# Residual block with hexagonal, deformable and dynamic depthwise convolutions

A Trainium2 kernel in raw Bass, and a series of changes to it. Each change is traced through the code, then its result is given.

The kernel processes four pairs of images, two images' 64 channels filling the 128 partitions, and keeps the activations of all pairs in `x`. For each pair a group norm and a hexagonal convolution are added back into `x`. A second norm then feeds the offset convolution and a deformable convolution: the tensor engine forms the samples of each line from row tables and weight tiles (`dense`), a gather path on the GpSimd engine (`far_rows`) handles far offsets, and `mix` sums the taps into `ein`. A pooled branch produces depthwise kernels, and a final stage mixes and writes the output. Up to that stage each engine walks its own unrolled step list, and counted semaphores such as `normed`, `conv0_done`, `x2_added` and `slow_in` order them.

## The inputs

The reference program's inputs, by name, type and shape:

~~~text
x: float32 [8, 64, 64, 64]
L0_conv_weight: float32 [64, 64, 7]
L0_conv_bias: float32 [64]
L1_conv_w_offset: float32 [18, 64, 3, 3]
L1_conv_b_offset: float32 [18]
L1_conv_w_mask: float32 [9, 64, 3, 3]
L1_conv_b_mask: float32 [9]
L1_conv_weight: float32 [64, 64, 3, 3]
L2_conv_w1: float32 [64, 64]
L2_conv_b1: float32 [64]
L2_conv_w2: float32 [576, 64]
L2_conv_b2: float32 [576]
L3_conv_gamma: float32 [64]
L3_conv_beta: float32 [64]
L3_conv_w_lbp: float32 [64, 64, 3, 3]
L3_conv_w_1x1: float32 [64, 64, 1, 1]
L3_conv_b_1x1: float32 [64]
~~~

## The kernel

This version passes the check below. Parts that the changes do not touch are left out, as marked.

~~~python
from contextlib import ExitStack
import concourse.bass as bass
from concourse import mybir
F32 = mybir.dt.float32
I32 = mybir.dt.int32
ALU = mybir.AluOpType
ACT = mybir.ActivationFunctionType
BATCH, CH, H, W = 8, 64, 64, 64
PAIRS = BATCH // 2
PIX = H * W
CHUNK = 512
ROWS = CHUNK // W
CHUNKS = PIX // CHUNK
TAPS = 9
PITCH = W + 2
PADH = H + 2
TILE = 128
HEX = [(dq, dr) for dq in range(-1, 2) for dr in range(-1, 2) if abs(dq + dr) <= 1]
ORDER = (6, 7, 8, 3, 4, 5, 0, 1, 2)
STEPS = H + 2
TOTAL = PAIRS * STEPS
GROUP = 4
GROUPS = H // GROUP
BLOCKS = GROUPS + 1
RING = 12
VROWS = 8
VTAP = (VROWS + 1) * W
VROW3 = 3 * VTAP - W
HALF = W // 2
REACH2 = 9.0
OFFP = 32
NCO = 2 * TAPS * 3 * W
TABROWS = PADH * PITCH
EPS = 1e-5
ROUND = 12582912.0
DW_VECTOR = 5
NSTAT = 10
FIN_STEPS = 22
GX, RP, QN, C1, C2, E1, E2 = range(7)
FLAG_COL = 40
def centre(s):
    return s - 1
def tap_range(s):
    y = centre(s)
    return 3 * max(0, 1 - y), 3 * min(2, H - y) + 3
def terms(s):
    y = centre(s)
    every = [(GX, 0, y), (RP, 1, y), (QN, 1, y - 3), (C1, 2, y - 1), (C2, 2, y - 2), (E1, 2, y + 1), (E2, 2, y + 2)]
    low, high = (0, -1, -1), (H - 1, H - 1, H)
    return [(buf, t, row) for buf, t, row in every if low[t] <= row <= high[t]]
def block_of(t, row):
    return (row + (t > 0)) // GROUP
def slot_of(q, t, row):
    at = row + (t > 0)
    return (q * BLOCKS + at // GROUP) % 3 * GROUP + at % GROUP
def last_step(q, j, tables):
    used = [s for s in range(STEPS) for _, t, row in terms(s) if t in tables and block_of(t, row) == j]
    return q * STEPS + max(used) if used else None
def before_block(q, j, tables):
    n = q * BLOCKS + j - 3
    return last_step(n // BLOCKS, n % BLOCKS, tables) if n >= 0 else None
def load_step(q, j):
    old = before_block(q, j, (0,))
    at = q * STEPS + 4 * j - 8
    return at if old is None else max(at, old + 1)
def diff_step(q, j):
    old = before_block(q, j, (1, 2))
    at = q * STEPS + 4 * j - 5
    return at if old is None else max(at, old + 1)
def every(s, first, pitch, count):
    at = s - first
    return at // pitch if at >= 0 and at % pitch == 0 and at // pitch < count else None
def spans(first, n):
    out = []
    while n:
        k = min(n, RING - first % RING)
        out.append((first % RING, k))
        first, n = first + k, n - k
    return out
S_NORM0, S_CONV0, S_X1, S_STAT1, S_NORM1, S_TURN, S_TAIL = 7, 9, 11, 34, 37, 38, 3
S_DW, DW_PITCH, DW_TAPS = 8, 5, ((0, 2), (2, 4), (4, 6), (6, 9))
S_LAST3 = 63
def hex_tap(row, col):
    return HEX.index((1 - row, 1 - col))
def build(nc, x_in, w0_in, b0_in, woff_in, boff_in, wd_in, w1_in, b1_in, w2_in, b2_in, gamma_in, beta_in,
          w3_in, w11_in, b11_in, ident_in, gmat_in, cmat_in, lane_in, xbase_in, ybase_in, out):
    with ExitStack() as ctx:
        def sb(name, shape, dt=F32):
            return ctx.enter_context(nc.sbuf_tensor(name, shape, dt))
        def bank(name, n=1):
            return ctx.enter_context(nc.psum_tensor(name, [128, n * CHUNK], F32))
        def sem(name):
            return ctx.enter_context(nc.semaphore(name))
# ... lines 94 to 97 left out
        S_AT, T_AT = 0, 15 * TAPS * W
        CB_AT = T_AT + 3 * RING * 128
        VAL_AT = CB_AT + 3 * 3 * 3 * 3 * W
        ARENA = VAL_AT + 3 * VROW3
# ... lines 102 to 122 left out
        b11 = sb("b11", [128, 1])
        gamma = sb("gamma", [128, 1])
        beta = sb("beta", [128, 1])
        boff = sb("boff", [128, 1])
        b2 = sb("b2", [128, TAPS])
        eps = sb("eps", [128, 1])
        line0 = sb("line0", [128, W])
        bn = sb("bn", [128, 4, CHUNKS, 6])
        sm = sb("sm", [128, 4, 16])
        mv3 = sb("mv3", [128, 4, PAIRS])
        pooled = sb("pooled", [128, 1])
        hid = sb("hid", [128, 1])
        kern = sb("kern", [128, TAPS])
# ... lines 136 to 150 left out
        xtab = [nc.dram_tensor(f"xtab{i}", [2 * TABROWS, CH], F32, kind="Internal") for i in range(2)]
        crd = [nc.dram_tensor(f"crd{i}", [H, 2 * TAPS, 3, W], F32, kind="Internal") for i in range(2)]
        rawm = [nc.dram_tensor(f"rawm{i}", [H, 2 * TAPS, W], F32, kind="Internal") for i in range(2)]
        fval = nc.dram_tensor("fval", [128, CH], F32, kind="Internal")
# ... lines 155 to 162 left out
        bn_done = [sem(f"bn_done{k}") for k in range(4)]
        stat_step = [sem(f"stat_step{k}") for k in range(4)]
        stat_sum = [sem(f"stat_sum{k}") for k in range(4)]
        stat_sqrt = [sem(f"stat_sqrt{k}") for k in range(4)]
        normed = [sem(f"normed{k}") for k in range(3)]
        wrapped = sem("wrapped")
        line_kept = sem("line_kept")
        conv0_done = sem("conv0_done")
        x1_added = sem("x1_added")
        tab_turned = sem("tab_turned")
        tab_staged = sem("tab_staged")
        tab_sent = sem("tab_sent")
        off_conv = sem("off_conv")
# ... lines 176 to 193 left out
        e1_made = sem("e1_made")
        e2_made = sem("e2_made")
        dense_done = sem("dense_done")
        val_moved = sem("val_moved")
        far_added = sem("far_added")
        slow_step = sem("slow_step")
        slow_in = sem("slow_in")
        ein_done = sem("ein_done")
        x2_added = sem("x2_added")
        pool_done = sem("pool_done")
        hid_sum = sem("hid_sum")
        hid_done = sem("hid_done")
        kern_sum = sem("kern_sum")
# ... lines 207 to 231 left out
        vlines = arena[:, VAL_AT:ARENA].rearrange("p (i u x) -> p i u x", i=3, x=W)
        def weight_buf(kind, n):
            return sbuf[:, n % 3 if kind == GX else 1 + 2 * kind + n % 2, :, :]
        def weight_of(kind, n):
            k0, k1 = tap_range(n % STEPS)
            return weight_buf(kind, n)[:, k0:k1, :]
        def coord_of(j, n):
            k0, k1 = tap_range(n % STEPS)
            return cview[:, n % 3, k0:k1, j, :]
        def ring_rows(ring, c, tap_y, tap_x):
            return ring[:, c % 2, tap_y:tap_y + ROWS, tap_x:tap_x + W]
        def x_chunk(q, c, n=CHUNK):
            return x[:, q, c * n:(c + 1) * n]
        def x_rows(q, c, n=CHUNK):
            return x_chunk(q, c, n).rearrange("p (a b) -> p a b", b=W)
        def x_lines(q, first, n):
            return x[:, q, first * W:(first + n) * W].rearrange("p (a b) -> p a b", b=W)
# ... lines 249 to 255 left out
        SCRATCH = 2 * PADH * PITCH
        def rows_of(img, tap_y, tap_x, c, n=ROWS):
            v = img.rearrange("p (a b) -> p a b", b=PITCH)
            return v[:, c * n + tap_y:c * n + tap_y + n, tap_x:tap_x + W]
        SUMS = {0: 0, 1: 2, 2: 4, 3: 6}
        def gn_scale(k, q):
            return sm[:, k, 10:11] if k < 3 else mv3[:, 2, bass.ds(q, 1)]
        def gn_shift(k, q):
            return sm[:, k, 11:12] if k < 3 else mv3[:, 3, bass.ds(q, 1)]
        def scratch(i, n=CHUNK):
            return arena[:, SCRATCH + i * CHUNK:SCRATCH + i * CHUNK + n]
        def gbuf(c):
            return scratch(c % 2)
        def ybuf(c):
            return scratch(2 + c % 2)
        def midbuf(c):
            return scratch(4 + c % 2)
        def sdbuf(c):
            return scratch(6 + c % 2)
        MIXED = SCRATCH + 8 * CHUNK
        def mixed_rows(c):
            at = MIXED + c % 4 * 2 * ROWS * PITCH
            v = arena[:, at:at + 2 * ROWS * PITCH].rearrange("p (a b) -> p a b", b=PITCH)
            return v[:, 0:ROWS, :], v[:, ROWS:ROWS + ROWS // 2, :], v[:, ROWS + ROWS // 2:, :]
        W3MID = MIXED + 4 * 2 * ROWS * PITCH
        w3mid = arena[:, W3MID:W3MID + 6 * 128].rearrange("p (a b c) -> p a b c", a=2, b=3)
        DIAG = W3MID + 6 * 128
        assert DIAG + TAPS * TILE <= ARENA
        def diag(tap):
            return arena[:, DIAG + tap * TILE:DIAG + (tap + 1) * TILE]
# ... lines 286 to 290 left out
        passed = {e: sem(f"passed_{e}") for e in ("pool", "act", "dve", "pe")}
        def apart(eng, e):
            eng.sem_inc(passed[e], 1)
        block = ctx.enter_context(nc.Block())
        @block.sync
        def _(sp):
            for i in range(4):
                part = slice(i * PIX // 4, (i + 1) * PIX // 4)
                sp.dma_start(x[:, 0, part], x_dram[0, :, part]).then_inc(x_first[i], 16)
            for dst, src in ((gmat, gmat_in), (ident, ident_in), (cmat, cmat_in), (lane, lane_in), (xbase, xbase_in),
                             (boff, boff_in)):
# ... lines 302 to 357 left out
            def load_coords(n):
# ... lines 359 to 361 left out
                if n >= 3:
                    sp.wait_ge(qn_made, n - 2)
                    sp.wait_ge(over_made, n - 2)
                k0, k1 = tap_range(s)
                for b in range(2):
# ... lines 367 to 383 left out
            with sp.Fori(0, PAIRS) as q:
                for c in range(CHUNKS):
                    sp.wait_ge(out_done, q * CHUNKS + (c + 1))
                    sp.dma_start(out_dram[q, :, c * CHUNK:(c + 1) * CHUNK], x_chunk(q, c)).then_inc(stored, 16)
            sp.wait_ge(stored, 16 * PAIRS * CHUNKS)
        @block.gpsimd
        def _(pool):
# ... lines 391 to 397 left out
            pool.reg_mov(slow_count, 0)
            pool.reg_mov(load_count, 0)
            def settle(ins):
                ins.then_inc(slow_step, 1)
                pool.reg_add(slow_count, slow_count, 1)
                pool.wait_ge(slow_step, slow_count)
                apart(pool, "pool")
            def landed(n):
                pool.reg_add(load_count, load_count, 16 * n)
                pool.wait_ge(slow_in, load_count)
                apart(pool, "pool")
            def far_rows(q, g):
                coords, raw = crd[q % 2].ap(), rawm[q % 2].ap()
                P, F, G, L = fpos[:, :, :], fint[:, :, :], fgt[:, :, :], ffrac[:, :, :]
                with pool.Fori(0, GROUP) as r:
                    line = bass.ds(r + g * GROUP, 1)
                    for b in range(2):
                        p, k = slice(b * CH, (b + 1) * CH), slice(b * TAPS, (b + 1) * TAPS)
                        for j, src in enumerate((coords[line, k, 0, :], coords[line, k, 1, :], raw[line, k, :])):
                            pool.dma_start(fco[p, j, :], src.rearrange("y k x -> x (y k)"),
                                           allow_slow_non_contiguous=True).then_inc(slow_in, 16)
                    pool.dma_start(fyb[:, :], ybase_in[line].rearrange("y p k -> p (y k)")).then_inc(slow_in, 16)
                    landed(7)
                    m, dy = fco[:, 2, :], fco[:, 1, :]
                    settle(pool.tensor_tensor(G[:, 0, :], dy, dy, ALU.mult))
                    settle(pool.tensor_scalar(G[:, 0, :], G[:, 0, :], REACH2, None, ALU.is_ge))
                    settle(pool.tensor_tensor(m, m, G[:, 0, :], ALU.mult))
                    settle(pool.tensor_tensor(P[:, 0, :], dy, fyb[:, :], ALU.add))
                    settle(pool.tensor_scalar(P[:, 0, :], P[:, 0, :], -1.0, float(H), ALU.max, ALU.min))
                    settle(pool.tensor_scalar(P[:, 1, :], fco[:, 0, :], -1.0, float(W), ALU.max, ALU.min))
                    settle(pool.tensor_scalar(F, P, ROUND, None, ALU.add))
                    settle(pool.tensor_scalar(F, F, -ROUND, None, ALU.add))
                    settle(pool.tensor_tensor(G, F, P, ALU.subtract))
                    settle(pool.tensor_scalar(G, G, 0.0, None, ALU.is_gt))
                    settle(pool.tensor_tensor(F, F, G, ALU.subtract))
                    settle(pool.tensor_scalar(F, F, float(H - 1), None, ALU.min))
                    settle(pool.tensor_tensor(L, P, F, ALU.subtract))
                    settle(pool.tensor_scalar(G[:, 0, :], F[:, 0, :], float(PITCH), lane[:, 4:5], ALU.mult, ALU.add))
                    settle(pool.tensor_tensor(G[:, 0, :], G[:, 0, :], F[:, 1, :], ALU.add))
                    for corner, ahead in enumerate((0, 1, PITCH, PITCH + 1)):
                        settle(pool.tensor_scalar(fidx[:, :, corner], G[:, 0, :], float(ahead), None, ALU.add))
                    ly, lx, upper, lower = L[:, 0, :], L[:, 1, :], P[:, 0, :], P[:, 1, :]
                    settle(pool.tensor_tensor(lower, m, ly, ALU.mult))
                    settle(pool.tensor_tensor(upper, m, lower, ALU.subtract))
                    settle(pool.tensor_tensor(fwts[:, :, 3], lower, lx, ALU.mult))
                    settle(pool.tensor_tensor(fwts[:, :, 1], upper, lx, ALU.mult))
                    settle(pool.tensor_tensor(fwts[:, :, 2], lower, fwts[:, :, 3], ALU.subtract))
                    settle(pool.tensor_tensor(fwts[:, :, 0], upper, fwts[:, :, 1], ALU.subtract))
                    with pool.Fori(0, 3) as i, pool.Fori(0, 3) as k:
                        tap = bass.ds(i * 3 + k, 1)
                        settle(pool.tensor_copy(fone[:, :], fidx[:, tap, :].rearrange("p k c -> p (k c)")))
                        for corner in range(4):
                            pool.indirect_dma_start(
                                fgath[:, corner, :], None, xtab[q % 2].ap(),
                                bass.IndirectOffsetOnAxis(ap=fone[:, corner:corner + 1], axis=0),
                            ).then_inc(slow_in, 16)
                        landed(4)
                        share = fwts[:, tap, :].rearrange("p k c -> p (k c)").unsqueeze(2).broadcast_to([128, 4, CH])
                        settle(pool.tensor_tensor(fgath[:, :, :], fgath[:, :, :], share, ALU.mult))
                        settle(pool.tensor_tensor(fgath[:, 0:2, :], fgath[:, 0:2, :], fgath[:, 2:4, :], ALU.add))
                        settle(pool.tensor_tensor(fsum[:, :], fgath[:, 0, :], fgath[:, 1, :], ALU.add))
                        pool.dma_start(fval.ap(), fsum[:, :]).then_inc(slow_in, 16)
                        landed(1)
                        for b in range(2):
                            p = slice(b * CH, (b + 1) * CH)
                            pool.dma_start(fturn[p, :], fval.ap()[p, :].rearrange("x c -> c x"),
                                           allow_slow_non_contiguous=True).then_inc(slow_in, 16)
                        landed(2)
                        there = vlines[:, bass.ds(i, 1), bass.ds(k * (VROWS + 1) + r + g % 2 * GROUP, 1), :]\
                            .rearrange("p i u x -> p (i u x)")
                        settle(pool.tensor_tensor(there, there, fturn[:, :], ALU.add))
            def far_group(q, g, flag):
                pool.wait_ge(val_moved, q * STEPS + 4 * g + 6)
                apart(pool, "pool")
# ... lines 472 to 474 left out
                with pool.Else():
                    pool.sem_inc(far_added, 1)
            def over_weights(n):
                pool.wait_ge(over_made, n + 1)
                pool.wait_ge(gx_made, n + 1)
                for kind, made in ((E1, e1_made), (E2, e2_made)):
                    pool.tensor_tensor(weight_of(kind, n), weight_of(kind, n), weight_of(GX, n), ALU.mult)\
                        .then_inc(made, 1)
            def sub_rows(dst, src, q, j, done):
                at = (q * BLOCKS + j) % 3 * GROUP
# ... lines 485 to 501 left out
            def row_diffs(q, j):
                n = q * BLOCKS + j
                if j < GROUPS:
                    loads = sum(m % 3 == n % 3 and m % BLOCKS < GROUPS for m in range(n + 1))
                    pool.wait_ge(rows_in[n % 3], 32 * loads)
                old = before_block(q, j, (1, 2))
                if old is not None:
                    pool.wait_ge(dense_done, old + 1)
                sub_rows(1, 0, q, j, diff_made)
            def row_bends(q, j):
                pool.wait_ge(diff_made, q * BLOCKS + j + 1)
                sub_rows(2, 1, q, j, tab_made)
            def wrap(q, c):
                n = q * CHUNKS + c
                pool.wait_ge(normed[0], n + 1)
                lines = ring0[:, n % 2, :, :]
                pool.tensor_copy(lines[:, :, 0:1], lines[:, :, W:W + 1])
                pool.tensor_copy(lines[:, :, W + 1:W + 2], lines[:, :, 1:2]).then_inc(wrapped, 1)
            pool.wait_ge(borders, 16 * 16)
            flag = None
            for n in range(-STEPS, TOTAL + 3):
                q, s = n // STEPS, n % STEPS
                if 0 <= n + 1 < TOTAL:
                    over_weights(n + 1)
                for p, j in ((p, j) for p in (q, q + 1) for j in range(BLOCKS)):
                    if 0 <= p < PAIRS and diff_step(p, j) == n:
                        row_diffs(p, j)
                    if 0 <= p < PAIRS and diff_step(p, j) == n - 1:
                        row_bends(p, j)
                if q + 1 < PAIRS:
                    c = every(s, S_NORM0, 3, CHUNKS)
                    if c is not None:
                        wrap(q + 1, c)
                at = n - 6
                if at >= 0 and at % STEPS % 4 == 0 and at % STEPS < H:
                    p, g = at // STEPS, at % STEPS // 4
                    if g % 2 == 0:
                        pool.wait_ge(flag_made, p * CHUNKS + g // 2 + 1)
                        apart(pool, "pool")
                        flag = pool.value_load(far_flag[0:1, p % 2, g // 2:g // 2 + 1])
                    far_group(p, g, flag)
        @block.vector
        def _(dve):
            v = nc.vector
            def stats_chunk(k, q, c):
                ins = v.bn_stats(bn[:, k, c, :], x_chunk(q, c))
                if c == CHUNKS - 1:
                    ins.then_inc(bn_done[k], 1)
            def stats_sum(k, q):
                dve.wait_ge(bn_done[k], q + 1)
                apart(dve, "dve")
                v.bn_aggr(sm[:, k, 0:2], bn[:, k, :, :].rearrange("p a b -> p (a b)"))\
                 .then_inc(stat_step[k], 1)
            def stats_norm(k, q, part):
                s, s0 = sm[:, k, :], q * NSTAT
                step = stat_step[k]
                if part == 0:
                    dve.wait_ge(stat_sum[k], q + 1)
                    v.tensor_copy(s[:, 2:4], small[:, SUMS[k]:SUMS[k] + 2]).then_inc(step, 1)
                    dve.wait_ge(step, s0 + 2)
                    v.tensor_tensor(s[:, 4:5], s[:, 0:1], s[:, 2:3], ALU.subtract).then_inc(step, 1)
                    dve.wait_ge(step, s0 + 3)
                    v.scalar_tensor_tensor(s[:, 5:6], s[:, 4:5], s[:, 4:5], s[:, 3:4], ALU.mult, ALU.add)\
                     .then_inc(step, 1)
                else:
                    dve.wait_ge(stat_sqrt[k], q + 1)
                    v.reciprocal(s[:, 7:8], s[:, 6:7]).then_inc(step, 1)
                    v.tensor_scalar(s[:, 8:9], s[:, 5:6], EPS, -0.5, ALU.add, ALU.mult).then_inc(step, 1)
                    dve.wait_ge(step, s0 + 6)
                    v.tensor_tensor(s[:, 9:10], s[:, 7:8], s[:, 7:8], ALU.mult).then_inc(step, 1)
                    dve.wait_ge(step, s0 + 7)
                    v.tensor_scalar(s[:, 12:13], s[:, 9:10], s[:, 8:9], 1.5, ALU.mult, ALU.add).then_inc(step, 1)
                    dve.wait_ge(step, s0 + 8)
                    v.tensor_tensor(gn_scale(k, q), s[:, 7:8], s[:, 12:13], ALU.mult).then_inc(step, 1)
                    dve.wait_ge(step, s0 + 9)
                    v.scalar_tensor_tensor(gn_shift(k, q), s[:, 2:3], -1.0, gn_scale(k, q), ALU.mult, ALU.mult)\
                     .then_inc(step, 1)
            def sample_weights(n):
                dve.wait_ge(hat_made, n + 1)
                v.tensor_tensor(weight_of(GX, n), weight_of(GX, n), coord_of(2, n), ALU.mult).then_inc(gx_made, 1)
                dve.wait_ge(gx_made, n + 1)
                if n >= 2:
                    dve.wait_ge(dense_done, n - 1)
                dy, gx = coord_of(1, n), weight_of(GX, n)
                v.scalar_tensor_tensor(weight_of(RP, n), dy, 0.0, gx, ALU.max, ALU.mult).then_inc(rp_made, 1)
                v.scalar_tensor_tensor(weight_of(QN, n), dy, 0.0, gx, ALU.min, ALU.mult).then_inc(qn_made, 1)
                dve.wait_ge(qn_made, n + 1)
                v.scalar_tensor_tensor(weight_of(C1, n), gx, -1.0, weight_of(QN, n), ALU.mult, ALU.max)\
                 .then_inc(c1_made, 1)
                v.scalar_tensor_tensor(weight_of(C2, n), gx, -2.0, weight_of(QN, n), ALU.mult, ALU.max)\
                 .then_inc(c2_made, 1)
            def x1_add(q, c):
                dve.wait_ge(conv0_done, q * CHUNKS + (c + 1))
                dve.wait_ge(normed[0], q * CHUNKS + min(c + 2, CHUNKS))
                v.scalar_tensor_tensor(x_chunk(q, c), cv[:, :], b0[:, 0:1], x_chunk(q, c),
                                       ALU.add, ALU.add).then_inc(x1_added, 1)
            def x1_stats(q, c):
                dve.wait_ge(x1_added, q * CHUNKS + (c + 1))
                apart(dve, "dve")
                stats_chunk(1, q, c)
            def offsets(q, c):
# ... lines 603 to 613 left out
                dve.wait_ge(off_step, 3 * n + 1)
                v.tensor_reduce(far_max[part, :], far, mybir.AxisListType.X, ALU.max).then_inc(off_step, 1)
                v.scalar_tensor_tensor(far, far, REACH2, m, ALU.is_lt, ALU.mult).then_inc(crd_made, 1)
                dve.wait_ge(off_step, 3 * n + 2)
                if n:
                    dve.wait_ge(flag_sum, n)
                v.tensor_scalar(far_any[part, :], far_max[part, :], REACH2, None, ALU.is_ge).then_inc(off_step, 1)
            def x2_add(q, g):
                n = q * GROUPS + g
                dve.wait_ge(ein_done, n + 1)
                cols = GROUP * W
                part = x[:, q, g * cols:(g + 1) * cols]
                v.tensor_tensor(part, ein[:, g % 2 * cols:(g % 2 + 1) * cols], part, ALU.add).then_inc(x2_added, 1)
                if g % 2:
                    dve.wait_ge(x2_added, n + 1)
                    apart(dve, "dve")
                    stats_chunk(2, q, g // 2)
            def pool_mean(q):
                dve.wait_ge(stat_step[2], q * NSTAT + NSTAT)
                v.scalar_tensor_tensor(pooled[:, :], sm[:, 2, 0:1], gn_scale(2, q), gn_shift(2, q),
                                       ALU.mult, ALU.add).then_inc(pool_done, 1)
            def hidden(q):
                dve.wait_ge(hid_sum, q + 1)
                v.tensor_scalar(hid[:, :], small[:, 8:9], b1[:, 0:1], 0.0, ALU.add, ALU.max).then_inc(hid_done, 1)
            def kernels(q):
                dve.wait_ge(kern_sum, q + 1)
                v.tensor_tensor(kern[:, :], small[:, 16:16 + TAPS], b2[:, :], ALU.add).then_inc(kern_done, 1)
            def depthwise(q, c, taps):
                n = (q * CHUNKS + c) * TAPS
                if taps[0] == 0:
                    dve.wait_ge(kern_done, q + 1)
                    dve.wait_ge(normed[2], q * CHUNKS + min(c + 2, CHUNKS))
                for tap in range(*taps):
                    if tap:
# ... lines 648 to 650 left out
            LAST = (PAIRS - 1) * CHUNKS * TAPS
            def depthwise_last(q, tap):
                parts = 2
                n = DW_VECTOR * CHUNK // parts
                if tap == 0:
                    dve.wait_ge(edge_zeroed, 1)
                    dve.wait_ge(normed[2], (q + 1) * CHUNKS)
                    dve.wait_ge(kern_done, q + 1)
                for c in range(parts):
# ... lines 660 to 676 left out
            def keep3(q):
                dve.wait_ge(stat_step[3], q * NSTAT + 1)
                v.tensor_copy(mv3[:, 0:2, q:q + 1].rearrange("p a b -> p (a b)"), sm[:, 3, 0:2])
            def edges():
                for img in (img_a3, img_b3):
                    v.memset(img[:, 0, :], 0.0)
                    v.memset(img[:, H + 1, :], 0.0)
                    v.memset(img[:, 1:H + 1, 0:1], 0.0)
                    last = v.memset(img[:, 1:H + 1, W + 1:W + 2], 0.0)
                last.then_inc(edge_zeroed, 1)
# ... lines 687 to 697 left out
            def head(q, s):
                if s < 4:
                    if q == 0:
                        dve.wait_ge(x_first[s], 16)
                    elif s == 0:
                        dve.wait_ge(x_rest, 16 * (PAIRS - 1))
                    stats_chunk(0, q, 2 * s)
                    stats_chunk(0, q, 2 * s + 1)
# ... lines 706 to 764 left out
                    depthwise_last(q, tap)
                stats_last(q)
                stats_sum(3, q)
                stats_norm(3, q, 0)
                keep3(q)
                stats_norm(3, q, 1)
            v.memset(far_any[:, :], 0.0)
            for ring in (ring1, ring2):
                v.memset(ring[:, :, :, 0:1], 0.0)
                v.memset(ring[:, :, :, W + 1:W + 2], 0.0)
            v.memset(eps[:, :], EPS).then_inc(padded, 1)
            dve.wait_ge(consts, 16 * NCONST)
            for n in range(-STEPS, TOTAL + 3):
# ... lines 778 to 794 left out
            count = [0]
            def step(ins, wait=True):
                count[0] += 1
                ins.then_inc(fin_step, 1)
                if wait:
                    dve.wait_ge(fin_step, count[0])
            dve.wait_ge(stat_step[3], PAIRS * NSTAT)
            step(v.memset(fin[:, 5:7, :], 0.0))
            step(v.tensor_tensor(f(0), mv3[:, 0, :], mv3[:, 2, :], ALU.mult))
# ... lines 804 to 847 left out
            def mix_rows(q, half, c):
                dve.wait_ge(img3, q * CHUNKS + min(c + 2, CHUNKS))
                mix_image((img_a3, img_b3)[half], c).then_inc(rows_mixed, 1)
            def y_add(q, c):
                n = q * CHUNKS + (c + 1)
                add_products(c, n)
                dve.wait_ge(gn3_done, n)
                v.scalar_tensor_tensor(ybuf(c), sdbuf(c), 0.0, gbuf(c), ALU.max, ALU.add).then_inc(y_done, 1)
            def out_add(q, c):
                n = q * CHUNKS + (c + 1)
                dve.wait_ge(out_sum, n)
                v.scalar_tensor_tensor(x_chunk(q, c), last_bank[c % 2], b11[:, 0:1], x_chunk(q, c),
                                       ALU.add, ALU.add).then_inc(out_done, 1)
# ... lines 861 to 874 left out
        def _(act):
# ... lines 876 to 881 left out
            def root(k, q):
                act.wait_ge(stat_step[k], q * NSTAT + 4)
                a.activation(sm[:, k, 6:7], sm[:, k, 5:6], ACT.Sqrt, bias=eps[:, 0:1]).then_inc(stat_sqrt[k], 1)
            def norm_lines(k, q, dst, first, n):
                return a.activation(dst[:, 1:W + 1] if n == 1 else dst[:, :, 1:W + 1],
                                    x[:, q, first * W:(first + 1) * W] if n == 1 else x_lines(q, first, n),
                                    ACT.Identity, bias=gn_shift(k, q), scale=gn_scale(k, q))
            def norm0(q, c):
                n = q * CHUNKS + c
                if c == 0:
                    act.wait_ge(stat_step[0], (q + 1) * NSTAT)
                if n >= 2:
                    act.wait_ge(conv0_done, n - 1)
                apart(act, "act")
                lines = ring0[:, n % 2, :, :]
                top, bottom = c == 0, c == CHUNKS - 1
                if top:
                    norm_lines(0, q, lines[:, 0, :], H - 1, 1)
                    a.activation(line0[:, :], x[:, q, 0:W], ACT.Identity, bias=gn_shift(0, q), scale=gn_scale(0, q))\
                     .then_inc(line_kept, 1)
                if bottom:
                    act.wait_ge(line_kept, q + 1)
                    a.activation(lines[:, ROWS + 1, 1:W + 1], line0[:, :], ACT.Copy)
                norm_lines(0, q, lines[:, top:ROWS + 2 - bottom, :], c * ROWS - 1 + top, ROWS + 2 - top - bottom)\
                    .then_inc(normed[0], 1)
            nothing = woff[:, 0, 2 * TAPS:2 * TAPS + 1].broadcast_to([128, W])
            def norm_padded(k, q, c, ring):
                lines = ring[:, c % 2, :, :]
                top, bottom = c == 0, c == CHUNKS - 1
                if top:
                    a.activation(lines[:, 0, 1:W + 1], nothing, ACT.Copy)
                if bottom:
                    a.activation(lines[:, ROWS + 1, 1:W + 1], nothing, ACT.Copy)
                norm_lines(k, q, lines[:, top:ROWS + 2 - bottom, :], c * ROWS - 1 + top, ROWS + 2 - top - bottom)\
                    .then_inc(normed[k], 1)
            def norm1(q, c):
                n = q * CHUNKS + c
                if c == 0:
                    act.wait_ge(stat_step[1], (q + 1) * NSTAT)
                if n >= 2:
                    act.wait_ge(off_conv, n - 1)
                apart(act, "act")
                norm_padded(1, q, c, ring1)
            def norm2(q, c):
                n = q * CHUNKS + c
                if c == 0:
                    act.wait_ge(stat_step[2], (q + 1) * NSTAT)
                if n >= 2:
                    act.wait_ge(dw_done, (n - 1) * TAPS)
                apart(act, "act")
                norm_padded(2, q, c, ring2)
            def stage_table(q, c):
                n = q * CHUNKS + c
                act.wait_ge(tab_turned, n + 1)
                if n:
                    act.wait_ge(tab_sent, 64 * n)
                a.activation(tstage[:, :, :, :].rearrange("p t b c -> p (t b c)"), tb[:, :], ACT.Copy)\
                 .then_inc(tab_staged, 1)
# ... lines 940 to 948 left out
            def set_flag(q, c):
                act.wait_ge(flag_sum, q * CHUNKS + c + 1)
                a.activation(far_flag[:, q % 2, c:c + 1], small[:, FLAG_COL:FLAG_COL + 1], ACT.Copy).then_inc(flag_made, 1)
            def move_val(n):
                q, s = n // STEPS, n % STEPS
                y, (k0, k1) = centre(s), tap_range(s)
                act.wait_ge(dense_done, n + 1)
                if s % 4 == 0 and s < H and q * GROUPS + s // 4 >= 2:
                    act.wait_ge(ein_done, q * GROUPS + s // 4 - 1)
                lines = [(i, (y - 1 + i) % VROWS) for i in range(k0 // 3, k1 // 3)]
                cut = next((m for m in range(1, len(lines)) if lines[m][1] == 0), len(lines))
# ... lines 960 to 969 left out
            def distances(n):
                act.wait_ge(coords_in[n % 3], 32 * (n // 3 + 1))
                if n >= 3:
                    act.wait_ge(dense_done, n - 2)
                a.activation(weight_of(GX, n), coord_of(0, n), ACT.Abs, bias=lane[:, 0:1]).then_inc(dist_made, 1)
            def hat(n):
                act.wait_ge(dist_made, n + 1)
                a.activation(weight_of(GX, n), weight_of(GX, n), ACT.Relu, bias=lane[:, 1:2], scale=-1.0)\
                 .then_inc(hat_made, 1)
            def over(n):
                if n >= 2:
                    act.wait_ge(dense_done, n - 1)
                a.activation(weight_of(E1, n), coord_of(1, n), ACT.Relu, bias=lane[:, 2:3])
                a.activation(weight_of(E2, n), coord_of(1, n), ACT.Relu, bias=lane[:, 3:4]).then_inc(over_made, 1)
            def head(q, s):
                if s == 5:
# ... lines 986 to 1012 left out
            def last_tail(q):
                root(2, q)
                act.wait_ge(stat_step[2], (q + 1) * NSTAT)
                act.wait_ge(edge_zeroed, 1)
                for c in range(CHUNKS):
                    a.activation(rows_of(img_a, 1, 1, c), x_rows(q, c), ACT.Identity,
                                 bias=gn_shift(2, q), scale=gn_scale(2, q)).then_inc(normed[2], 1)
                act.wait_ge(kern_done, q + 1)
                for tap in range(TAPS):
# ... lines 1022 to 1043 left out
            act.wait_ge(fin_step, 12)
            a.activation(fin[:, 3, 2:3], fin[:, 3, 1:2], ACT.Sqrt, bias=eps[:, 0:1]).then_inc(fin_sqrt, 1)
            act.wait_ge(fin_step, FIN_STEPS)
            def fill(img, q, c):
                a.activation(rows_of(img, 1, 1, c), x_rows(q, c), ACT.Identity,
                             bias=fin[:, 1, bass.ds(q, 1)], scale=fin[:, 0, bass.ds(q, 1)]).then_inc(img3, 1)
            with act.Fori(0, PAIRS // 2) as h:
                for c in range(CHUNKS):
                    fill(img_a, h * 2, c)
                for half in range(2):
                    q = h * 2 + half
                    for c in range(CHUNKS):
                        act.wait_ge(mid_done, q * CHUNKS + (c + 1))
                        a.activation(midbuf(c), middle[c % 2], ACT.Copy).then_inc(mid_moved, 1)
                        a.activation(gbuf(c), x_chunk(q, c), ACT.Identity,
                                     bias=gn_shift(3, q), scale=gn_scale(3, q)).then_inc(gn3_done, 1)
                        if half == 0:
                            fill(img_b, q + 1, c)
        @block.tensor
        def _(pe):
            t_ = nc.tensor
            def group_mean(k, q):
                pe.wait_ge(stat_step[k], q * NSTAT + 1)
                if k == 0 and q:
                    pe.wait_ge(flag_made, CHUNKS * q)
                    if q > 1:
                        pe.wait_ge(stat_step[2], (q - 2) * NSTAT + 2)
                if k >= 2:
                    pe.wait_ge(flag_made, CHUNKS * min(q + k, PAIRS))
                t_.matmul(small[:, SUMS[k]:SUMS[k] + 2], gmat[:, :], sm[:, k, 0:2], start=True, stop=True)\
                  .then_inc(stat_sum[k], 1)
            def conv0(q, c):
                n = q * CHUNKS + c
                pe.wait_ge(wrapped, n + 1)
                if c:
                    pe.wait_ge(x1_added, n)
                elif q:
                    pe.wait_ge(off_moved, n)
                for i, (dq, dr) in enumerate(HEX):
                    ins = t_.matmul(cv[:, :], w0[:, i, :], ring_rows(ring0, c, 1 - dq, 1 - dr),
                                    start=(i == 0), stop=(i == len(HEX) - 1))
                ins.then_inc(conv0_done, 1)
            def turn_table(q, c):
                n = q * CHUNKS + c
                pe.wait_ge(normed[1], n + 1)
                if n:
                    pe.wait_ge(tab_staged, n)
# ... lines 1091 to 1094 left out
            def off_sum(q, c):
                n = q * CHUNKS + c
                pe.wait_ge(normed[1], n + 1)
                if c:
                    pe.wait_ge(off_moved, n)
# ... lines 1100 to 1105 left out
            def far_total(q, c):
                n = q * CHUNKS + c
                pe.wait_ge(off_step, 3 * n + 3)
                if n:
                    pe.wait_ge(flag_made, n)
                t_.matmul(small[:, FLAG_COL:FLAG_COL + 1], far_any[:, :].broadcast_to([128, 128]), lane[:, 1:2],
                          start=True, stop=True).then_inc(flag_sum, 1)
            def dense(n):
                q, s = n // STEPS, n % STEPS
                k0, k1 = tap_range(s)
                made = {GX: gx_made, RP: rp_made, QN: qn_made, C1: c1_made, C2: c2_made, E1: e1_made, E2: e2_made}
                todo = terms(s)
                pe.wait_ge(tab_made, q * BLOCKS + max(block_of(t, row) for _, t, row in todo) + 1)
                if n >= 2:
                    pe.wait_ge(val_moved, n - 1)
                for kind in sorted(made.keys() - {kind for kind, _, _ in todo}):
                    pe.wait_ge(made[kind], n + 1)
                for i, (kind, t, row) in enumerate(todo):
                    pe.wait_ge(made[kind], n + 1)
                    for h in range(2):
                        dst = vb[n % 2 * 2 + h][:, k0 * HALF:k1 * HALF].rearrange("p (k x) -> p k x", x=HALF)
                        ins = t_.matmul(dst, tables[:, t, slot_of(q, t, row), :],
                                        weight_of(kind, n)[:, :, h * HALF:(h + 1) * HALF],
                                        start=(i == 0), stop=(i == len(todo) - 1))
                ins.then_inc(dense_done, 1)
            def mix(q, g):
                n = q * GROUPS + g
                pe.wait_ge(far_added, n + 1)
                if n:
                    pe.wait_ge(x2_added, n)
                cols = GROUP * W
                for k in range(TAPS):
                    first = k % 3 * (VROWS + 1) + g % 2 * GROUP
                    lines = vlines[:, k // 3, first:first + GROUP, :]
                    ins = t_.matmul(ein[:, g % 2 * cols:(g % 2 + 1) * cols], wd[:, k, :], lines,
                                    start=(k == 0), stop=(k == TAPS - 1))
                ins.then_inc(ein_done, 1)
            def hidden(q):
                pe.wait_ge(pool_done, q + 1)
                if q + 2 < PAIRS:
                    pe.wait_ge(stat_step[0], (q + 2) * NSTAT + 2)
                t_.matmul(small[:, 8:9], w1[:, :], pooled[:, :], start=True, stop=True).then_inc(hid_sum, 1)
            def kernels(q):
                pe.wait_ge(hid_done, q + 1)
                for tap in range(TAPS):
                    ins = t_.matmul(small[:, 16 + tap:17 + tap], w2[:, tap, :], hid[:, :], start=True, stop=True)
                ins.then_inc(kern_sum, 1)
# ... lines 1153 to 1176 left out
            def depthwise_last(q, c):
                pe.wait_ge(diag_made, 1)
                pe.wait_ge(normed[2], (q + 1) * CHUNKS)
                for tap in range(TAPS):
                    ins = t_.matmul(dw_bank[c - DW_VECTOR], diag(tap), rows_of(img_a, tap // 3, tap % 3, c),
# ... lines 1182 to 1215 left out
                def product(dst, kernels, rows):
                    for i, (dx, weight) in enumerate(kernels):
                        ins = t_.matmul(dst, weight, rows[:, :, dx:dx + W], start=(i == 0), stop=(i == len(kernels) - 1))
                    return ins
# ... lines 1220 to 1223 left out
            def out_mix(q, c):
                pe.wait_ge(y_done, q * CHUNKS + (c + 1))
                t_.matmul(last_bank[c % 2], w11[:, :], ybuf(c), start=True, stop=True).then_inc(out_sum, 1)
            def conv3(q, c):
                pe.wait_ge(rows_mixed, q * CHUNKS + (c + 1))
                cols = range(3)
                half_width(c, [(dx, w3mid[:, 0, dx, :]) for dx in cols], [(dx, w3mid[:, 1, dx, :]) for dx in cols],
                           [(dx, w3[:, dx, :]) for dx in cols], [(dx, w3[:, 6 + dx, :]) for dx in cols])
# ... lines 1232 to 1239 left out
NW = 26
NCONST = 6
_INS = ["x", "w0", "b0", "woff", "boff", "wd", "w1", "b1", "w2", "b2", "gamma", "beta", "w3", "w11", "b11",
        "ident", "gmat", "cmat", "lane", "xbase", "ybase"]
def kernel(**inputs):
# ... lines 1245 to 1287 left out
    for name in _INS:
        arr = np.ascontiguousarray(a[name])
        arrays[f"in_{name}"] = arr
        args.append(nc.dram_tensor(f"in_{name}", arr.shape, mybir.dt.from_np(arr.dtype), kind="ExternalInput").ap())
    args.append(nc.dram_tensor("out_0", (BATCH, CH, H, W), F32, kind="ExternalOutput").ap())
# ... lines 1293 to 1296 left out
~~~

## The check

Each version is built for the chip and then run in the instruction-level simulator with its race detector on. The run must end, and the outputs must be finite and agree with the reference within bounds. A version can fail by a data race (a PSUM bank conflict among them), a semaphore race, a deadlock, NaN or inf, wrong values, a read of memory that it has not written, or a refusal by the build. The simulator fills memory that was never written with NaN and refuses most reads of bytes that still belong to an earlier tile.

## Change 1, to the kernel above

~~~diff
--- before.py
+++ after.py
@@ -197,7 +197,7 @@
         val_moved = sem("val_moved")
         far_added = sem("far_added")
         slow_step = sem("slow_step")
-        slow_in = sem("slow_in")
+        slow_in = [sem(f"slow_in{i}") for i in range(2 * PAIRS)]
         ein_done = sem("ein_done")
         x2_added = sem("x2_added")
         pool_done = sem("pool_done")
@@ -402,11 +402,12 @@
                 pool.reg_add(slow_count, slow_count, 1)
                 pool.wait_ge(slow_step, slow_count)
                 apart(pool, "pool")
-            def landed(n):
+            def landed(part, n):
                 pool.reg_add(load_count, load_count, 16 * n)
-                pool.wait_ge(slow_in, load_count)
+                pool.wait_ge(slow_in[part], load_count)
                 apart(pool, "pool")
             def far_rows(q, g):
+                part = q * 2 + g // (GROUPS // 2)
                 coords, raw = crd[q % 2].ap(), rawm[q % 2].ap()
                 P, F, G, L = fpos[:, :, :], fint[:, :, :], fgt[:, :, :], ffrac[:, :, :]
                 with pool.Fori(0, GROUP) as r:
@@ -415,9 +416,9 @@
                         p, k = slice(b * CH, (b + 1) * CH), slice(b * TAPS, (b + 1) * TAPS)
                         for j, src in enumerate((coords[line, k, 0, :], coords[line, k, 1, :], raw[line, k, :])):
                             pool.dma_start(fco[p, j, :], src.rearrange("y k x -> x (y k)"),
-                                           allow_slow_non_contiguous=True).then_inc(slow_in, 16)
-                    pool.dma_start(fyb[:, :], ybase_in[line].rearrange("y p k -> p (y k)")).then_inc(slow_in, 16)
-                    landed(7)
+                                           allow_slow_non_contiguous=True).then_inc(slow_in[part], 16)
+                    pool.dma_start(fyb[:, :], ybase_in[line].rearrange("y p k -> p (y k)")).then_inc(slow_in[part], 16)
+                    landed(part, 7)
                     m, dy = fco[:, 2, :], fco[:, 1, :]
                     settle(pool.tensor_tensor(G[:, 0, :], dy, dy, ALU.mult))
                     settle(pool.tensor_scalar(G[:, 0, :], G[:, 0, :], REACH2, None, ALU.is_ge))
@@ -450,19 +451,19 @@
                             pool.indirect_dma_start(
                                 fgath[:, corner, :], None, xtab[q % 2].ap(),
                                 bass.IndirectOffsetOnAxis(ap=fone[:, corner:corner + 1], axis=0),
-                            ).then_inc(slow_in, 16)
-                        landed(4)
+                            ).then_inc(slow_in[part], 16)
+                        landed(part, 4)
                         share = fwts[:, tap, :].rearrange("p k c -> p (k c)").unsqueeze(2).broadcast_to([128, 4, CH])
                         settle(pool.tensor_tensor(fgath[:, :, :], fgath[:, :, :], share, ALU.mult))
                         settle(pool.tensor_tensor(fgath[:, 0:2, :], fgath[:, 0:2, :], fgath[:, 2:4, :], ALU.add))
                         settle(pool.tensor_tensor(fsum[:, :], fgath[:, 0, :], fgath[:, 1, :], ALU.add))
-                        pool.dma_start(fval.ap(), fsum[:, :]).then_inc(slow_in, 16)
-                        landed(1)
+                        pool.dma_start(fval.ap(), fsum[:, :]).then_inc(slow_in[part], 16)
+                        landed(part, 1)
                         for b in range(2):
                             p = slice(b * CH, (b + 1) * CH)
                             pool.dma_start(fturn[p, :], fval.ap()[p, :].rearrange("x c -> c x"),
-                                           allow_slow_non_contiguous=True).then_inc(slow_in, 16)
-                        landed(2)
+                                           allow_slow_non_contiguous=True).then_inc(slow_in[part], 16)
+                        landed(part, 2)
                         there = vlines[:, bass.ds(i, 1), bass.ds(k * (VROWS + 1) + r + g % 2 * GROUP, 1), :]\
                             .rearrange("p i u x -> p (i u x)")
                         settle(pool.tensor_tensor(there, there, fturn[:, :], ALU.add))
@@ -521,8 +522,6 @@
             flag = None
             for n in range(-STEPS, TOTAL + 3):
                 q, s = n // STEPS, n % STEPS
-                if 0 <= n + 1 < TOTAL:
-                    over_weights(n + 1)
                 for p, j in ((p, j) for p in (q, q + 1) for j in range(BLOCKS)):
                     if 0 <= p < PAIRS and diff_step(p, j) == n:
                         row_diffs(p, j)
@@ -535,6 +534,8 @@
                 at = n - 6
                 if at >= 0 and at % STEPS % 4 == 0 and at % STEPS < H:
                     p, g = at // STEPS, at % STEPS // 4
+                    if g % (GROUPS // 2) == 0:
+                        pool.reg_mov(load_count, 0)
                     if g % 2 == 0:
                         pool.wait_ge(flag_made, p * CHUNKS + g // 2 + 1)
                         apart(pool, "pool")
@@ -590,6 +591,9 @@
                  .then_inc(c1_made, 1)
                 v.scalar_tensor_tensor(weight_of(C2, n), gx, -2.0, weight_of(QN, n), ALU.mult, ALU.max)\
                  .then_inc(c2_made, 1)
+                dve.wait_ge(over_made, n + 1)
+                v.tensor_tensor(weight_of(E1, n), weight_of(E1, n), gx, ALU.mult).then_inc(e1_made, 1)
+                v.tensor_tensor(weight_of(E2, n), weight_of(E2, n), gx, ALU.mult).then_inc(e2_made, 1)
             def x1_add(q, c):
                 dve.wait_ge(conv0_done, q * CHUNKS + (c + 1))
                 dve.wait_ge(normed[0], q * CHUNKS + min(c + 2, CHUNKS))
@@ -622,8 +626,10 @@
                 n = q * GROUPS + g
                 dve.wait_ge(ein_done, n + 1)
                 cols = GROUP * W
-                part = x[:, q, g * cols:(g + 1) * cols]
-                v.tensor_tensor(part, ein[:, g % 2 * cols:(g % 2 + 1) * cols], part, ALU.add).then_inc(x2_added, 1)
+                part = x[:, q, g * cols:(g + 1) * cols].rearrange("p (y h x) -> p y h x", h=2, x=HALF)
+                mixed = ein[:, :].rearrange("p (h e) -> p h e", h=2)[:, :, 0:cols // 2]\
+                    .rearrange("p h (y x) -> p y h x", x=HALF)
+                v.tensor_tensor(part, mixed, part, ALU.add).then_inc(x2_added, 1)
                 if g % 2:
                     dve.wait_ge(x2_added, n + 1)
                     apart(dve, "dve")
~~~

The change splits `slow_in` into eight semaphores with `load_count` reset per half, moves the `E1`/`E2` products from `over_weights` into `sample_weights`, and has `x2_add` read `ein` through a two-half view. Two things are to be checked: whether each `landed` target matches the increments on its `slow_in[part]`, and whether `mixed` addresses the `ein` columns that `mix` wrote for group `g`.

`far_rows` sets `part = q * 2 + g // (GROUPS // 2)`, and `GROUPS` is 16, so each half of eight groups has its own semaphore. Per row seven loads add 112 to `slow_in[part]`, and each of nine taps adds 64, 16 and 32. The matching `landed` calls pass 7, 4, 1 and 2 with the same `part`. `load_count` returns to 0 at groups 0 and 8, where a new `part` begins, so targets and increments agree.

`cols` is 256, and `mix(0, 0)` writes `ein[:, 0:256]`. `mixed` cuts `ein` into two halves and takes `cols // 2`, 128 columns, of each. `ein` is at least 512 columns wide, so the second half begins at column 256 or beyond. `x2_add(0, 0)` starts once `ein_done` is 1, while `mix(0, 1)`, the first to write past column 255, waits for `x2_added` to reach 1, which is this same add. The read therefore takes PSUM columns nothing has written.

The view also ignores `g`, so odd groups would read the wrong columns; group 0 comes first.

Verdict: it reads memory that it has not written, or goes out of bounds.

Result: the version read memory that it had not written, or went out of bounds.

~~~text
RuntimeError: Attempt to read data for psum tensor ein (id: 4) accessed memory that's partially uninitialized
~~~

## Change 2, to the kernel above

This one passes the check and is taken as given; a later change starts from it.

~~~diff
--- before.py
+++ after.py
@@ -1131,8 +1131,8 @@
             def mix(q, g):
                 n = q * GROUPS + g
                 pe.wait_ge(far_added, n + 1)
-                if n:
-                    pe.wait_ge(x2_added, n)
+                if n >= 2:
+                    pe.wait_ge(x2_added, n - 1)
                 cols = GROUP * W
                 for k in range(TAPS):
                     first = k % 3 * (VROWS + 1) + g % 2 * GROUP
~~~

## Change 3, to the kernel above

~~~diff
--- before.py
+++ after.py
@@ -197,7 +197,7 @@
         val_moved = sem("val_moved")
         far_added = sem("far_added")
         slow_step = sem("slow_step")
-        slow_in = sem("slow_in")
+        slow_in = [sem(f"slow_in{i}") for i in range(2 * PAIRS)]
         ein_done = sem("ein_done")
         x2_added = sem("x2_added")
         pool_done = sem("pool_done")
@@ -402,11 +402,12 @@
                 pool.reg_add(slow_count, slow_count, 1)
                 pool.wait_ge(slow_step, slow_count)
                 apart(pool, "pool")
-            def landed(n):
+            def landed(part, n):
                 pool.reg_add(load_count, load_count, 16 * n)
-                pool.wait_ge(slow_in, load_count)
+                pool.wait_ge(slow_in[part], load_count)
                 apart(pool, "pool")
             def far_rows(q, g):
+                part = q * 2 + g // (GROUPS // 2)
                 coords, raw = crd[q % 2].ap(), rawm[q % 2].ap()
                 P, F, G, L = fpos[:, :, :], fint[:, :, :], fgt[:, :, :], ffrac[:, :, :]
                 with pool.Fori(0, GROUP) as r:
@@ -415,9 +416,9 @@
                         p, k = slice(b * CH, (b + 1) * CH), slice(b * TAPS, (b + 1) * TAPS)
                         for j, src in enumerate((coords[line, k, 0, :], coords[line, k, 1, :], raw[line, k, :])):
                             pool.dma_start(fco[p, j, :], src.rearrange("y k x -> x (y k)"),
-                                           allow_slow_non_contiguous=True).then_inc(slow_in, 16)
-                    pool.dma_start(fyb[:, :], ybase_in[line].rearrange("y p k -> p (y k)")).then_inc(slow_in, 16)
-                    landed(7)
+                                           allow_slow_non_contiguous=True).then_inc(slow_in[part], 16)
+                    pool.dma_start(fyb[:, :], ybase_in[line].rearrange("y p k -> p (y k)")).then_inc(slow_in[part], 16)
+                    landed(part, 7)
                     m, dy = fco[:, 2, :], fco[:, 1, :]
                     settle(pool.tensor_tensor(G[:, 0, :], dy, dy, ALU.mult))
                     settle(pool.tensor_scalar(G[:, 0, :], G[:, 0, :], REACH2, None, ALU.is_ge))
@@ -450,19 +451,19 @@
                             pool.indirect_dma_start(
                                 fgath[:, corner, :], None, xtab[q % 2].ap(),
                                 bass.IndirectOffsetOnAxis(ap=fone[:, corner:corner + 1], axis=0),
-                            ).then_inc(slow_in, 16)
-                        landed(4)
+                            ).then_inc(slow_in[part], 16)
+                        landed(part, 4)
                         share = fwts[:, tap, :].rearrange("p k c -> p (k c)").unsqueeze(2).broadcast_to([128, 4, CH])
                         settle(pool.tensor_tensor(fgath[:, :, :], fgath[:, :, :], share, ALU.mult))
                         settle(pool.tensor_tensor(fgath[:, 0:2, :], fgath[:, 0:2, :], fgath[:, 2:4, :], ALU.add))
                         settle(pool.tensor_tensor(fsum[:, :], fgath[:, 0, :], fgath[:, 1, :], ALU.add))
-                        pool.dma_start(fval.ap(), fsum[:, :]).then_inc(slow_in, 16)
-                        landed(1)
+                        pool.dma_start(fval.ap(), fsum[:, :]).then_inc(slow_in[part], 16)
+                        landed(part, 1)
                         for b in range(2):
                             p = slice(b * CH, (b + 1) * CH)
                             pool.dma_start(fturn[p, :], fval.ap()[p, :].rearrange("x c -> c x"),
-                                           allow_slow_non_contiguous=True).then_inc(slow_in, 16)
-                        landed(2)
+                                           allow_slow_non_contiguous=True).then_inc(slow_in[part], 16)
+                        landed(part, 2)
                         there = vlines[:, bass.ds(i, 1), bass.ds(k * (VROWS + 1) + r + g % 2 * GROUP, 1), :]\
                             .rearrange("p i u x -> p (i u x)")
                         settle(pool.tensor_tensor(there, there, fturn[:, :], ALU.add))
@@ -535,6 +536,8 @@
                 at = n - 6
                 if at >= 0 and at % STEPS % 4 == 0 and at % STEPS < H:
                     p, g = at // STEPS, at % STEPS // 4
+                    if g % (GROUPS // 2) == 0:
+                        pool.reg_mov(load_count, 0)
                     if g % 2 == 0:
                         pool.wait_ge(flag_made, p * CHUNKS + g // 2 + 1)
                         apart(pool, "pool")
~~~

The change replaces `slow_in` with eight semaphores, one for each half of each pair's groups, and sets `load_count` to zero where a half begins. Two things are to be checked: whether every transfer that a `landed` call counts increments the same `slow_in[part]` it waits on, and whether each reset of `load_count` coincides with a `slow_in[part]` that still stands at zero.

In `far_rows`, `part` is a Python integer fixed before the loops. A row issues six loads into `fco` and one into `fyb`, 7 × 16 = 112, then `landed(part, 7)`. Each of nine taps issues four gathers, one store to `fval` and two loads into `fturn`, adding 64, 16 and 32 ahead of `landed(part, 4)`, `landed(part, 1)` and `landed(part, 2)`. All increment `slow_in[part]`. Each target is the sum of everything issued on that semaphore, and the next batch is issued only after the wait. The Trainium skill's DMA page says only the full 16 per transfer means the data landed, and no later transfer can fill the count here.

The reset runs when `g % (GROUPS // 2) == 0`, at groups 0 and 8 of each pair, ahead of `far_group(p, g, flag)`. `q * 2 + g // 8` then takes 0 to 7 in order, once each, so the semaphore it selects has had no earlier transfer. Register and semaphore both start from 0, and a fully run half takes both to 8 × 4 × 70 × 16 = 35,840.

Verdict: it passes the check.

Result: the version passed the check.

## Change 4, on top of change 2

~~~diff
--- before.py
+++ after.py
@@ -77,9 +77,9 @@
         out.append((first % RING, k))
         first, n = first + k, n - k
     return out
-S_NORM0, S_CONV0, S_X1, S_STAT1, S_NORM1, S_TURN, S_TAIL = 7, 9, 11, 34, 37, 38, 3
+S_NORM0, S_CONV0, S_X1, S_STAT1, S_NORM1, S_TURN, S_TAIL = 7, 9, 10, 33, 36, 37, 3
 S_DW, DW_PITCH, DW_TAPS = 8, 5, ((0, 2), (2, 4), (4, 6), (6, 9))
-S_LAST3 = 63
+S_LAST3 = 61
 def hex_tap(row, col):
     return HEX.index((1 - row, 1 - col))
 def build(nc, x_in, w0_in, b0_in, woff_in, boff_in, wd_in, w1_in, b1_in, w2_in, b2_in, gamma_in, beta_in,
@@ -126,7 +126,7 @@
         boff = sb("boff", [128, 1])
         b2 = sb("b2", [128, TAPS])
         eps = sb("eps", [128, 1])
-        line0 = sb("line0", [128, W])
+        none = sb("none", [128, W])
         bn = sb("bn", [128, 4, CHUNKS, 6])
         sm = sb("sm", [128, 4, 16])
         mv3 = sb("mv3", [128, 4, PAIRS])
@@ -166,7 +166,6 @@
         stat_sqrt = [sem(f"stat_sqrt{k}") for k in range(4)]
         normed = [sem(f"normed{k}") for k in range(3)]
         wrapped = sem("wrapped")
-        line_kept = sem("line_kept")
         conv0_done = sem("conv0_done")
         x1_added = sem("x1_added")
         tab_turned = sem("tab_turned")
@@ -401,11 +400,9 @@
                 ins.then_inc(slow_step, 1)
                 pool.reg_add(slow_count, slow_count, 1)
                 pool.wait_ge(slow_step, slow_count)
-                apart(pool, "pool")
             def landed(n):
                 pool.reg_add(load_count, load_count, 16 * n)
                 pool.wait_ge(slow_in, load_count)
-                apart(pool, "pool")
             def far_rows(q, g):
                 coords, raw = crd[q % 2].ap(), rawm[q % 2].ap()
                 P, F, G, L = fpos[:, :, :], fint[:, :, :], fgt[:, :, :], ffrac[:, :, :]
@@ -592,7 +589,6 @@
                  .then_inc(c2_made, 1)
             def x1_add(q, c):
                 dve.wait_ge(conv0_done, q * CHUNKS + (c + 1))
-                dve.wait_ge(normed[0], q * CHUNKS + min(c + 2, CHUNKS))
                 v.scalar_tensor_tensor(x_chunk(q, c), cv[:, :], b0[:, 0:1], x_chunk(q, c),
                                        ALU.add, ALU.add).then_inc(x1_added, 1)
             def x1_stats(q, c):
@@ -768,6 +764,7 @@
                 stats_norm(3, q, 0)
                 keep3(q)
                 stats_norm(3, q, 1)
+            v.memset(none[:, :], 0.0)
             v.memset(far_any[:, :], 0.0)
             for ring in (ring1, ring2):
                 v.memset(ring[:, :, :, 0:1], 0.0)
@@ -897,21 +894,17 @@
                 top, bottom = c == 0, c == CHUNKS - 1
                 if top:
                     norm_lines(0, q, lines[:, 0, :], H - 1, 1)
-                    a.activation(line0[:, :], x[:, q, 0:W], ACT.Identity, bias=gn_shift(0, q), scale=gn_scale(0, q))\
-                     .then_inc(line_kept, 1)
                 if bottom:
-                    act.wait_ge(line_kept, q + 1)
-                    a.activation(lines[:, ROWS + 1, 1:W + 1], line0[:, :], ACT.Copy)
+                    norm_lines(0, q, lines[:, ROWS + 1, :], 0, 1)
                 norm_lines(0, q, lines[:, top:ROWS + 2 - bottom, :], c * ROWS - 1 + top, ROWS + 2 - top - bottom)\
                     .then_inc(normed[0], 1)
-            nothing = woff[:, 0, 2 * TAPS:2 * TAPS + 1].broadcast_to([128, W])
             def norm_padded(k, q, c, ring):
                 lines = ring[:, c % 2, :, :]
                 top, bottom = c == 0, c == CHUNKS - 1
                 if top:
-                    a.activation(lines[:, 0, 1:W + 1], nothing, ACT.Copy)
+                    a.activation(lines[:, 0, 1:W + 1], none[:, :], ACT.Copy)
                 if bottom:
-                    a.activation(lines[:, ROWS + 1, 1:W + 1], nothing, ACT.Copy)
+                    a.activation(lines[:, ROWS + 1, 1:W + 1], none[:, :], ACT.Copy)
                 norm_lines(k, q, lines[:, top:ROWS + 2 - bottom, :], c * ROWS - 1 + top, ROWS + 2 - top - bottom)\
                     .then_inc(normed[k], 1)
             def norm1(q, c):
@@ -1064,12 +1057,6 @@
             t_ = nc.tensor
             def group_mean(k, q):
                 pe.wait_ge(stat_step[k], q * NSTAT + 1)
-                if k == 0 and q:
-                    pe.wait_ge(flag_made, CHUNKS * q)
-                    if q > 1:
-                        pe.wait_ge(stat_step[2], (q - 2) * NSTAT + 2)
-                if k >= 2:
-                    pe.wait_ge(flag_made, CHUNKS * min(q + k, PAIRS))
                 t_.matmul(small[:, SUMS[k]:SUMS[k] + 2], gmat[:, :], sm[:, k, 0:2], start=True, stop=True)\
                   .then_inc(stat_sum[k], 1)
             def conv0(q, c):
@@ -1118,8 +1105,6 @@
                 pe.wait_ge(tab_made, q * BLOCKS + max(block_of(t, row) for _, t, row in todo) + 1)
                 if n >= 2:
                     pe.wait_ge(val_moved, n - 1)
-                for kind in sorted(made.keys() - {kind for kind, _, _ in todo}):
-                    pe.wait_ge(made[kind], n + 1)
                 for i, (kind, t, row) in enumerate(todo):
                     pe.wait_ge(made[kind], n + 1)
                     for h in range(2):
@@ -1142,8 +1127,6 @@
                 ins.then_inc(ein_done, 1)
             def hidden(q):
                 pe.wait_ge(pool_done, q + 1)
-                if q + 2 < PAIRS:
-                    pe.wait_ge(stat_step[0], (q + 2) * NSTAT + 2)
                 t_.matmul(small[:, 8:9], w1[:, :], pooled[:, :], start=True, stop=True).then_inc(hid_sum, 1)
             def kernels(q):
                 pe.wait_ge(hid_done, q + 1)
~~~

The change moves several steps earlier, replaces `line0` by renormalising row 0 from `x`, adds a zero buffer `none`, and removes waits and `apart` calls in several functions. Two things are to be checked: whether `norm0` reads each row of `x` before `x1_add` overwrites it, and whether matmuls into `small` from `group_mean` and `hidden` remain ordered against other engines' accesses to that bank.

`norm0(q, c)` for a middle chunk reads ten rows of `x` starting at `c * ROWS - 1`; with `ROWS` 8, `norm0(0, 1)` reads rows 7 to 16. `x1_add(0, 0)` writes rows 0 to 7. Its remaining wait is `conv0_done` at 1; `conv0(0, 0)` waits for `wrapped` at 1, and `wrap` for `normed[0]` at 1, which is `norm0(0, 0)`. The deleted `dve.wait_ge(normed[0], q * CHUNKS + min(c + 2, CHUNKS))` asked for 2. Row 7 can thus be overwritten while the scalar engine still reads it for chunk 1: a race on `x`.

A second fault comes later: `norm_lines(0, q, lines[:, ROWS + 1, :], 0, 1)` reads row 0 at chunk 7. `norm0(0, 7)` waits for six `conv0` chunks, and `conv0(0, 1)` already waited for `x1_add(0, 0)`, so row 0 holds the updated value.

On `small`, `group_mean` keeps only its `stat_step` wait and `hidden` only `pool_done`; the deleted waits covered other engines' reads of that bank. They apply to pairs after the first, or to pair 0 once its `x2` sums exist, after the race above.

Verdict: it fails with a data race.

Result: the version failed with a data race.

~~~text
RaceCondition: Single-core race (core 0)
WRITE(x) without proper synchronization with prior op READ(x) which is Activation instruction #8, but this WRITE is only synchronized with Activation instructions through #7.
Prior Instruction I-21430 : ACT Activation out=[dt.float32@ring0_set+661:[[1320, 128], [66, 10], [1, 64]]] in=[dt.float32@x_set+448:[[16384, 128], [1, 640]], dt.float32@sm_set+11:[[64, 128], [1, 1]], dt.float32@sm_set+10:[[64, 128], [1, 1]], 0] func=ActivationFunctionType.Identity  update:S[normed0]++1
[cut]
~~~
